# Overlap of the last batch's attention tail with FFN block 0, exchange of the FFN's PSUM banks, and a new order of the opening loads

A Trainium2 kernel in raw Bass, reviewed for correctness before it was run.

## The reference

~~~python
import numpy as np
import jax
import jax.numpy as jnp
def _softmax(x, axis=-1):
    return jax.nn.softmax(x, axis=axis)
def _gelu(x):
    return jax.nn.gelu(x, approximate=True)
def _silu(x):
    return jax.nn.silu(x)
def _sigmoid(x):
    return jax.nn.sigmoid(x)
def _layernorm(x, axis=-1, eps=1e-05):
    m = jnp.mean(x, axis=axis, keepdims=True)
    v = jnp.var(x, axis=axis, keepdims=True)
    return (x - m) / jnp.sqrt(v + eps)
def _scatter_add(tgt, idx, src, axis=0):
    return tgt.at[idx].add(src)
def _segment_sum(src, seg, n):
    return jax.ops.segment_sum(src, seg, n)
kernel_name = 'mk_decoder_postln_d1_seqx_r4_f02ba1'
def setup_inputs(seed: int=0):
    np.random.seed(seed)
    _w = jnp.asarray
    def _rec_inputs():
        import jax
        import jax.numpy as jnp
        _rk = jax.random.key(seed)
        x = 7.22e-05 + 1 * jax.random.normal(jax.random.fold_in(_rk, 1), (16, 256, 256), jnp.float32)
        _lenS = 256 - jax.random.randint(jax.random.fold_in(_rk, 7), (16,), 0, max(1, 256 // 4) + 1, jnp.int32)
        _lenS2 = 256 - jax.random.randint(jax.random.fold_in(_rk, 8), (16,), 0, max(1, 256 // 4) + 1, jnp.int32)
        _ctx_1024P = jax.random.normal(jax.random.fold_in(_rk, 11), (16, 16, 256), jnp.float32)
        _ctx_1024c = jax.random.dirichlet(jax.random.fold_in(_rk, 511), 0.3 * jnp.ones((16,), jnp.float32), (16, 256))
        _ctx_1024t = jnp.einsum('bsk,bkd->bsd', _ctx_1024c, _ctx_1024P)
        _ctx_1024t = _ctx_1024t * jax.lax.rsqrt(jnp.mean(jnp.square(_ctx_1024t)) + 1e-12) * 0.953939
        ctx_1024 = 4.13588e-05 + 0.999923 * (_ctx_1024t + 0.3 * jax.random.normal(jax.random.fold_in(_rk, 611), (16, 256, 256), jnp.float32))
        itok_BxSx2_0_63 = jax.random.randint(jax.random.fold_in(_rk, 12), (16, 256, 2), 0, 64, jnp.int32)
        return (x, ctx_1024, itok_BxSx2_0_63)
    x, ctx_1024, itok_BxSx2_0_63 = _rec_inputs()
    def _L0_attn_setup():
        import jax, jax.numpy as jnp
        import numpy as np
        NUM_HEADS = 32
        EPS = 1e-15
        key = jax.random.key(seed)
        k1, k2, k3, k4 = jax.random.split(key, 4)
        B, N, C = (8, 1024, 256)
        x = jax.random.normal(k1, (B, N, C), dtype=jnp.float32)
        qkv_weight = jax.random.normal(k2, (3 * C, C), dtype=jnp.float32) * C ** (-0.5)
        proj_weight = jax.random.normal(k3, (C, C), dtype=jnp.float32) * C ** (-0.5)
        proj_bias = jax.random.normal(k4, (C,), dtype=jnp.float32) * 0.01
        return {'x': x, 'qkv_weight': qkv_weight, 'proj_weight': proj_weight, 'proj_bias': proj_bias}
    _L0_attn_all = _L0_attn_setup()
    _L0_attn_in = {k: v for k, v in _L0_attn_all.items() if k in ('qkv_weight', 'proj_weight', 'proj_bias')}
    del _L0_attn_all
    def _L0_xattn_setup():
        import jax, jax.numpy as jnp
        import numpy as np
        ROPE_BASE = 100.0
        def _rope1d(tok, pos):
            D = tok.shape[-1]
            inv_freq = 1.0 / ROPE_BASE ** (jnp.arange(0, D, 2, dtype=jnp.float32) / D)
            ang = pos[..., None].astype(jnp.float32) * inv_freq
            cos = jnp.concatenate([jnp.cos(ang), jnp.cos(ang)], -1)[:, None]
            sin = jnp.concatenate([jnp.sin(ang), jnp.sin(ang)], -1)[:, None]
            x1, x2 = jnp.split(tok, 2, axis=-1)
            rot = jnp.concatenate([-x2, x1], -1)
            return tok * cos.astype(tok.dtype) + rot * sin.astype(tok.dtype)
        def _rope2d(tok, pos):
            t_y, t_x = jnp.split(tok, 2, axis=-1)
            return jnp.concatenate([_rope1d(t_y, pos[..., 0]), _rope1d(t_x, pos[..., 1])], -1)
        key0 = jax.random.key(seed)
        ks = jax.random.split(key0, 10)
        B, Nq, Nk, C, H = (4, 512, 512, 256, 16)
        s = 1.0 / np.sqrt(C)
        return {'query': jax.random.normal(ks[0], (B, Nq, C), jnp.float32), 'key': jax.random.normal(ks[1], (B, Nk, C), jnp.float32), 'value': jax.random.normal(ks[2], (B, Nk, C), jnp.float32), 'qpos': jax.random.randint(ks[3], (B, Nq, 2), 0, 64), 'kpos': jax.random.randint(ks[4], (B, Nk, 2), 0, 64), 'Wq': jax.random.normal(ks[5], (C, C), jnp.float32) * s, 'Wk': jax.random.normal(ks[6], (C, C), jnp.float32) * s, 'Wv': jax.random.normal(ks[7], (C, C), jnp.float32) * s, 'Wo': jax.random.normal(ks[8], (C, C), jnp.float32) * s, 'bo': jax.random.normal(ks[9], (C,), jnp.float32) * 0.01}
    _L0_xattn_all = _L0_xattn_setup()
    _L0_xattn_in = {k: v for k, v in _L0_xattn_all.items() if k in ('Wq', 'Wk', 'Wv', 'Wo', 'bo')}
    del _L0_xattn_all
    def _L0_ffn_setup():
        import jax, jax.numpy as jnp
        import numpy as np
        D_MODEL, D_FF, RANK = (256, 1024, 64)
        B, S = (4, 1024)
        key = jax.random.key(seed)
        ks = jax.random.split(key, 7)
        return {'x': jax.random.normal(ks[0], (B, S, D_MODEL), dtype=jnp.float32), 'U1': jax.random.normal(ks[1], (D_MODEL, RANK), dtype=jnp.float32) * 0.02, 'V1': jax.random.normal(ks[2], (RANK, D_FF), dtype=jnp.float32) * 0.02, 'b1': jnp.zeros((D_FF,), dtype=jnp.float32), 'U2': jax.random.normal(ks[3], (D_FF, RANK), dtype=jnp.float32) * 0.02, 'V2': jax.random.normal(ks[4], (RANK, D_MODEL), dtype=jnp.float32) * 0.02, 'b2': jnp.zeros((D_MODEL,), dtype=jnp.float32)}
    _L0_ffn_all = _L0_ffn_setup()
    _L0_ffn_in = {k: v for k, v in _L0_ffn_all.items() if k in ('U1', 'V1', 'b1', 'U2', 'V2', 'b2')}
    del _L0_ffn_all
    return {'x': x, 'ctx_1024': ctx_1024, 'itok_BxSx2_0_63': itok_BxSx2_0_63, 'L0_attn_qkv_weight': _L0_attn_in['qkv_weight'], 'L0_attn_proj_weight': _L0_attn_in['proj_weight'], 'L0_attn_proj_bias': _L0_attn_in['proj_bias'], 'L0_xattn_Wq': _L0_xattn_in['Wq'], 'L0_xattn_Wk': _L0_xattn_in['Wk'], 'L0_xattn_Wv': _L0_xattn_in['Wv'], 'L0_xattn_Wo': _L0_xattn_in['Wo'], 'L0_xattn_bo': _L0_xattn_in['bo'], 'L0_ffn_U1': _L0_ffn_in['U1'], 'L0_ffn_V1': _L0_ffn_in['V1'], 'L0_ffn_b1': _L0_ffn_in['b1'], 'L0_ffn_U2': _L0_ffn_in['U2'], 'L0_ffn_V2': _L0_ffn_in['V2'], 'L0_ffn_b2': _L0_ffn_in['b2']}
def reference(x, ctx_1024, itok_BxSx2_0_63, L0_attn_qkv_weight, L0_attn_proj_weight, L0_attn_proj_bias, L0_xattn_Wq, L0_xattn_Wk, L0_xattn_Wv, L0_xattn_Wo, L0_xattn_bo, L0_ffn_U1, L0_ffn_V1, L0_ffn_b1, L0_ffn_U2, L0_ffn_V2, L0_ffn_b2):
    import jax
    import jax.numpy as jnp
    def _L0_attn_ref(x, qkv_weight, proj_weight, proj_bias):
        import jax, jax.numpy as jnp
        import numpy as np
        NUM_HEADS = 32
        EPS = 1e-15
        B, N, C = x.shape
        H = NUM_HEADS
        D = C // H
        qkv = jax.nn.relu(jnp.einsum('bnc,oc->bno', x, qkv_weight))
        qkv = qkv.reshape(B, N, 3, H, D)
        q, k, v = (qkv[:, :, 0], qkv[:, :, 1], qkv[:, :, 2])
        v_pad = jnp.concatenate([v, jnp.ones((B, N, H, 1), dtype=v.dtype)], axis=-1)
        vk = jnp.einsum('bnhe,bnhd->bhed', v_pad.astype(jnp.float32), k.astype(jnp.float32))
        vk_q = jnp.einsum('bhed,bnhd->bnhe', vk, q.astype(jnp.float32))
        proj_input = (vk_q[..., :D] / (vk_q[..., D:] + EPS)).astype(qkv.dtype)
        proj_input = proj_input.reshape(B, N, C)
        y = jnp.einsum('bnc,oc->bno', proj_input, proj_weight) + proj_bias
        return y
    def _L0_xattn_ref(query, key, value, qpos, kpos, Wq, Wk, Wv, Wo, bo):
        import jax, jax.numpy as jnp
        import numpy as np
        ROPE_BASE = 100.0
        def _rope1d(tok, pos):
            D = tok.shape[-1]
            inv_freq = 1.0 / ROPE_BASE ** (jnp.arange(0, D, 2, dtype=jnp.float32) / D)
            ang = pos[..., None].astype(jnp.float32) * inv_freq
            cos = jnp.concatenate([jnp.cos(ang), jnp.cos(ang)], -1)[:, None]
            sin = jnp.concatenate([jnp.sin(ang), jnp.sin(ang)], -1)[:, None]
            x1, x2 = jnp.split(tok, 2, axis=-1)
            rot = jnp.concatenate([-x2, x1], -1)
            return tok * cos.astype(tok.dtype) + rot * sin.astype(tok.dtype)
        def _rope2d(tok, pos):
            t_y, t_x = jnp.split(tok, 2, axis=-1)
            return jnp.concatenate([_rope1d(t_y, pos[..., 0]), _rope1d(t_x, pos[..., 1])], -1)
        B, Nq, C = query.shape
        H = 16
        D = C // H
        scale = D ** (-0.5)
        q = (query @ Wq.T).reshape(B, Nq, H, D).transpose(0, 2, 1, 3)
        k = (key @ Wk.T).reshape(B, key.shape[1], H, D).transpose(0, 2, 1, 3)
        v = (value @ Wv.T).reshape(B, value.shape[1], H, D).transpose(0, 2, 1, 3)
        q = _rope2d(q.astype(jnp.float16), qpos).astype(jnp.float32)
        k = _rope2d(k.astype(jnp.float16), kpos).astype(jnp.float32)
        scores = jnp.einsum('bhqd,bhkd->bhqk', q, k) * scale
        attn = jax.nn.softmax(scores, axis=-1)
        x = jnp.einsum('bhqk,bhkd->bhqd', attn, v)
        x = x.transpose(0, 2, 1, 3).reshape(B, Nq, C)
        return x @ Wo.T + bo
    def _L0_ffn_ref(x, U1, V1, b1, U2, V2, b2):
        import jax, jax.numpy as jnp
        import numpy as np
        D_MODEL, D_FF, RANK = (256, 1024, 64)
        B, S = (4, 1024)
        P = jnp.einsum('bsd,dr->bsr', x, U1)
        H = jax.nn.gelu(jnp.einsum('bsr,rf->bsf', P, V1) + b1)
        Q = jnp.einsum('bsf,fr->bsr', H, U2)
        return jnp.einsum('bsr,rd->bsd', Q, V2) + b2
    x = _layernorm(x + _L0_attn_ref(x, L0_attn_qkv_weight, L0_attn_proj_weight, L0_attn_proj_bias), axis=-1)
    x = _layernorm(x + _L0_xattn_ref(x, ctx_1024, ctx_1024, itok_BxSx2_0_63, itok_BxSx2_0_63, L0_xattn_Wq, L0_xattn_Wk, L0_xattn_Wv, L0_xattn_Wo, L0_xattn_bo), axis=-1)
    x = _layernorm(x + _L0_ffn_ref(x, L0_ffn_U1, L0_ffn_V1, L0_ffn_b1, L0_ffn_U2, L0_ffn_V2, L0_ffn_b2), axis=-1)
    return x
_drawn_inputs = setup_inputs
def setup_inputs(seed=0):
    import zlib
    import numpy as np
    out = dict(_drawn_inputs(seed))
    spreads = {'L0_ffn_b1': (0.0, 0.8), 'L0_ffn_b2': (0.0, 0.8)}
    factors = {'L0_attn_proj_bias': 7.435,
     'L0_xattn_bo': 6.253,
     'L0_ffn_U1': 8.0,
     'L0_ffn_V1': 8.0,
     'L0_ffn_U2': 8.0,
     'L0_ffn_V2': 8.0}
    for name, (base, spread) in spreads.items():
        noise = np.random.default_rng([zlib.crc32(name.encode()), seed]).standard_normal(out[name].shape)
        drawn = base * np.exp(spread * noise) if base else spread * noise
        out[name] = jnp.asarray(drawn.astype(out[name].dtype))
    for name, factor in factors.items():
        out[name] = (out[name] * factor).astype(out[name].dtype)
    return out
~~~

## The kernel before

This version passed the check below.

Parts that the change does not touch are left out, as marked.

~~~python
from contextlib import ExitStack
import numpy as np
import concourse.bass as bass
from concourse import mybir
F32 = mybir.dt.float32
F32R = mybir.dt.float32r
F16 = mybir.dt.float16
I32 = mybir.dt.int32
U32 = mybir.dt.uint32
ALU = mybir.AluOpType
ACT = mybir.ActivationFunctionType
AX = mybir.AxisListType
P = 128
B, T, C = 16, 256, 256
TT = T // P
CC = C // P
H1, D1 = 32, 8
G1 = P // D1
H2, D2 = 16, 16
HG = 6
NG = -(-H2 // HG)
QR = HG * D2
HEADS = [h for g in range(CC) for h in range(8 * g, 8 * g + HG)] + [h for h in range(H2) if h % 8 >= HG]
NQ = 8
HC = 4
HP = 32
VW = P + G1
R, F = 64, 1024
FB = 512
NFB = B * T // FB
NF = F // P
SCALE = float(D2) ** -0.5
LN_EPS = 1e-5
DEN_EPS = 1e-15
MAX_UNIT = 256.0
MAX_CLAMP = 1.6e7
MAGIC = 1.5 * 2.0 ** 23
TWO_PI = 2 * np.pi
PI_A = 6.28125
PI_B = float(np.float32(np.float32((TWO_PI - PI_A) * 2 ** 20).round() / 2 ** 20))
PI_C = float(np.float32(TWO_PI - PI_A - PI_B))
HALF_PI = float(np.float32(np.pi / 2))
PI_LOW = 3.1415925
# ... lines 44 to 46 left out
def build(nc, a):
    ctx = ExitStack()
    with ctx:
        def sb(name, shape, dt=F32):
            return ctx.enter_context(nc.sbuf_tensor(name, shape, dt))
        def pb(name, shape, dt=F32):
            return ctx.enter_context(nc.psum_tensor(name, shape, dt))
        def sem(name):
            return ctx.enter_context(nc.semaphore(name))
# ... lines 56 to 147 left out
        SC = [pb(f"SC{i}", [P, HC, T]) for i in range(2)]
        FR = [pb(f"FR{i}", [P, 512]) for i in range(2)]
        BK = [pb(f"BK{i}", [P, 512]) for i in range(2)]
# ... lines 151 to 198 left out
        N_W_REST = 9
        N_ONES, N_ZEROS = 3, 7
        N_K_DMA = H2
        LAST = B - 1
        def flat(ap):
            return ap.rearrange("p a b -> p (a b)")
        stages = (early[:, 8 * T:8 * T + 3 * CC * C], early[:, 14 * T:16 * T], x2b_flat[:, 0:2 * T],
                  x2b_flat[:, 2 * T:4 * T])
        split = [(st, flat(tiles[0][:]), flat(tiles[1][:]))
                 for st, tiles in zip(stages, (w_qkv1, w_v2, w_k2, w_q2))]
        split += [(stage_v1, w_v1[0][:], w_v1[1][:]), (stage_d2, w_d2[0][:], w_d2[1][:])]
        N_STAGED = [16, 16, 16, 16, 32, 32]
        N_MAIN = 4
        block = ctx.enter_context(nc.Block())
        @block.sync
        def _(sp):
            def load_x(m, par):
                wait(sp, s_xs, m - 1)
                sp.dma_start(x_fm[:, par], a["x_fm"][bass.ds(m, 1)].rearrange("o p c t -> (o p) c t")
                             ).then_inc(s_x_fm[par], 16)
                wait(sp, s_cs, m - 1)
                sp.dma_start(c_fm[:, par], a["c_fm"][bass.ds(m, 1)].rearrange("o p c t -> (o p) c t")
                             ).then_inc(s_c_fm[par], 16)
                wait(sp, s_xb, m - 1)
                sp.dma_start(x_tm[:, par], a["x_tm"][bass.ds(m, 1)].rearrange("o p c t -> (o p) c t")
                             ).then_inc(s_x_tm[par], 16)
            def place_k(n, par):
                wait_apart(sp, s_k_rope, n + 1)
                wait(sp, s_s2_mm, NQ * (n - 1))
                for i, h in enumerate(HEADS):
                    src, dst = D2 * (h % 8), D2 * (i % HG)
                    sp.dma_start(k_blk[par][dst:dst + D2, i, :], k_rope[src:src + D2, par, h // 8, :]
                                 ).then_inc(s_k_placed[par], 16)
            def stage_in(k, dst, name):
                sp.dma_start(dst, a[name]).then_inc(s_stage[k], 16)
            stage_in(0, split[0][0], "w_qkv1")
            load_x(0, 0)
            for c in range(2):
                sp.dma_start(pos[64 * c:64 * c + 64], a["pos"][c].unsqueeze(0).broadcast_to([4, B, T])
                             ).then_inc(s_pos, 16)
            sp.dma_start(vk_mask[:], a["vk_mask"]).then_inc(s_front_const, 16)
            stage_in(1, split[1][0], "w_v2")
            sp.dma_start(ident[:], a["ident"]).then_inc(s_front_const, 16)
            sp.dma_start(w_p1[:], a["w_p1"]).then_inc(s_w_rest, 16)
            stage_in(2, split[2][0], "w_k2")
            stage_in(3, split[3][0], "w_q2")
            load_x(1, 1)
            for dst, name in ((w_o2, "w_o2"), (w_u1, "w_u1"), (w_u2, "w_u2"), (b_ff1, "b_ff1")):
                sp.dma_start(dst[:], a[name]).then_inc(s_w_rest, 16)
            for h in range(2):
                stage_in(4, stage_v1[R * h:R * h + R], "w_v1")
                stage_in(5, stage_d2[R * h:R * h + R], "w_d2")
            sp.wait_ge(s_tab, 3)
            for half_, what in ((0, 0), (1, 0)):
                for c in range(2):
                    sp.dma_start(a["rope"][0, c, half_].rearrange("f (b t) -> (f b) t", b=B),
                                 tab[64 * c:64 * c + 64, what]).then_inc(s_tab_out, 16)
            for half_, what in ((0, 2), (1, 1)):
                for c in range(2):
                    sp.dma_start(a["rope"][1, c, half_].rearrange("f (b t) -> (f b) t", b=B),
                                 tab[64 * c:64 * c + 64, what]).then_inc(s_tab_out, 16)
            sp.wait_ge(s_tab_out, 16 * 8)
            for i, dst in enumerate((cos_t, sin_t)):
                sp.dma_start(dst[:], a["rope"][i].rearrange("c h f n -> (c h f) n").unsqueeze(0)
                             .broadcast_to([8, D2, B * T])).then_inc(s_tab_in, 16)
            sp.wait_ge(s_zeros, N_ZEROS)
            place_k(0, 0)
            def keep(p, par):
# ... lines 267 to 269 left out
                wait_apart(sp, s_x2_out, 16 * (p + 1))
            def step(b, par, ahead=True, tail=True):
                if ahead:
                    load_x(b + 2, par)
                place_k(b + 1, 1 - par)
                if tail:
                    keep(b - 1, 1 - par)
            step(0, 0, tail=False)
            with sp.Fori(0, 6) as i:
                step(2 * i + 1, 1)
# ... lines 280 to 284 left out
            def fetch(i, h):
                sp.dma_start(x2_blk[:, h], a["x2"][bass.ds(2 * i + h, 1)].rearrange("o p t c -> (o p) t c")
                             ).then_inc(s_x2_in[h], 16)
            def ffn_block(i, more=True):
                for h in range(2):
                    if more:
# ... lines 291 to 305 left out
        def _(pool):
            def split_in(m, h, par, src, dst, loaded, used, s_hi, s_lo):
                wait(pool, loaded[par], 16 * (h + 1))
                wait_apart(pool, *used)
                hi, lo, x = flat(dst[0][:]), flat(dst[1][:]), flat(src[:, par])
                pool.tensor_scalar(hi, x, 1.0, 0.0, ALU.mult, ALU.add).then_inc(s_hi, 1)
                pool.wait_ge(s_hi, m + 1)
                pool.tensor_tensor(lo, x, hi.bitcast(F32), ALU.subtract).then_inc(s_lo, 1)
            def split_x(m, h, par):
                split_in(m, h, par, x_fm, xs_fm, s_x_fm, (s_q1_mm, m), s_x_hi, s_xs)
            def split_c(m, h, par):
                split_in(m, h, par, c_fm, cs_fm, s_c_fm, (s_v2_mm, m), s_c_hi, s_cs)
            def residual_bias(m, h, par):
                pool.wait_ge(s_x_tm[par], 16 * (h + 1))
                wait(pool, s_proj_ev, m)
                pool.tensor_tensor(xb_tm[:], x_tm[:, par], b_p1[:].unsqueeze(1).broadcast_to([P, TT, C]),
                                   ALU.add).then_inc(s_xb, 1)
            def rope_k(n, h, par):
                cos, sin = (t[:, bass.ds(n * T, T)].unsqueeze(1).broadcast_to([P, CC, T]) for t in (cos_t, sin_t))
# ... lines 325 to 329 left out
                pool.wait_ge(s_k_part, 2 * n + 2)
                pool.tensor_tensor(k_rope[:, par], k_cos[:], k_sin[:], ALU.add).then_inc(s_k_rope, 1)
            def rstd1(n):
                pool.wait_ge(s_ve1, n + 1)
                pool.tensor_tensor(rs1[:], ve1[:], minus_half[:], ALU.pow).then_inc(s_rs1, 1)
            def residual2(n, par):
                pool.wait_ge(s_x1, 2 * n + 2)
                wait(pool, s_wo_ev, n - 1)
                pool.tensor_tensor(x1b[:, par], x1_tm[:], b_o2[:].unsqueeze(1).broadcast_to([P, TT, C]),
                                   ALU.add).then_inc(s_x1b, 1)
            def norm2(p):
                pool.wait_ge(s_ve2, 2 * p + 2)
                pool.tensor_tensor(rs2[:], ve2[:], minus_half[:], ALU.pow).then_inc(s_rs2, 1)
                wait_apart(pool, s_rs2, p + 1)
                for t in range(TT):
                    pool.tensor_scalar(x2_tm[:, t], y2[:, t], nm2[:, t:t + 1], rs2[:, t:t + 1],
                                       ALU.add, ALU.mult).then_inc(s_x2, 1)
            def keep_x2(p, par):
                pool.wait_ge(s_x2, 2 * p + 2)
                if isinstance(p, int):
                    wait(pool, s_x2_out, 16 * (p - 1))
                pool.tensor_tensor(x2b[:, par], x2_tm[:],
                                   b_ff2[:].unsqueeze(1).broadcast_to([P, TT, C]), ALU.add).then_inc(s_x2b, 1)
            def step(b, h, h_ahead, par, front=True, tail=True, ahead=True):
                if front:
                    rope_k(b + 1, h, 1 - par)
# ... lines 356 to 373 left out
            for i in range(2):
                pool.memset(v_aug[i][:], 1.0).then_inc(s_ones, 1)
                pool.memset(k_blk[i][0:QR].bitcast(F32), 0.0).then_inc(s_zeros, 1)
            pool.wait_ge(s_w_rest, 16 * N_W_REST)
            pool.wait_ge(s_half, 1)
            residual_bias(0, 0, 0)
# ... lines 380 to 386 left out
            for k in (4, 5):
                pool.wait_ge(s_w_hi, k + 1)
                src, hi, lo = split[k]
                pool.tensor_tensor(lo, src, hi.bitcast(F32), ALU.subtract).then_inc(s_ff_lo, 1)
            step(0, 0, 1, 0, tail=False)
            with pool.Fori(0, 6) as i:
                step(2 * i + 1, i + 1, i + 1, 1)
                step(2 * i + 2, i + 1, i + 2, 0)
            step(B - 3, (B - 2) // 2, (B - 1) // 2, 1)
            step(B - 2, (B - 1) // 2, None, 0, ahead=False)
            step(LAST, None, None, 1, front=False, ahead=False)
            norm2(LAST)
            keep_x2(LAST, 1)
            def norm3(i):
                for h in range(2):
                    pool.wait_ge(s_ve3, 4 * i + 2 * h + 2)
                    pool.tensor_tensor(rs3[:, h], ve3[:, h], minus_half[:], ALU.pow).then_inc(s_rs3, 1)
                    wait_apart(pool, s_rs3, 2 * i + h + 1)
                    if not isinstance(i, int) or i > 0:
                        wait_apart(pool, s_out[h], 16 * i)
                    for t in range(TT):
                        pool.tensor_scalar(y_out[:, h, t], y3[:, h, t], nm3[:, h, t:t + 1], rs3[:, h, t:t + 1],
                                           ALU.add, ALU.mult).then_inc(s_y, 1)
            norm3(0)
            with pool.Fori(1, NFB) as i:
                norm3(i)
        @block.scalar
        def _(act):
            act.dma_start(ident16[:], a["ident16"]).then_inc(s_w_rest, 16)
            act.dma_start(freq[:], a["freq"]).then_inc(s_pos, 16)
            act.dma_start(shift_rows[QR:P, :], a["shift_rows"]).then_inc(s_pos, 16)
            for dst, name in ((b_p1, "b_p1"), (b_o2, "b_o2"), (b_ff2, "b_ff2")):
                act.dma_start(dst[:], a[name].unsqueeze(0).broadcast_to([P, C])).then_inc(s_w_rest, 16)
            def weights_hi(k):
                act.wait_ge(s_stage[k], N_STAGED[k])
                src, hi, _ = split[k]
                act.activation(hi, src, ACT.Copy).then_inc(s_w_hi, 1)
            weights_hi(0)
            act.wait_ge(s_ang, 8)
            act.activation(tab[:, 0], red[:, 1], ACT.Sin).then_inc(s_tab, 1)
            act.activation(tab[:, 1], red[:, 0], ACT.Sin).then_inc(s_tab, 1)
            act.activation(tab[:, 2], red[:, 0], ACT.Sin, scale=-1.0).then_inc(s_tab, 1)
            act.preload_act_table(ACT.Exp)
            for k in range(1, N_MAIN):
                weights_hi(k)
            act.wait_ge(s_ones, N_ONES)
            def ev_q1(n):
                act.wait_ge(s_q1_mm, n + 1)
                act.activation(q1_fm[:].rearrange("p c t -> p (c t)"), FR[0][:], ACT.Relu).then_inc(s_q1_ev, 1)
            def ev_kv1(n, t):
                act.wait_ge(s_kv1_mm, 2 * n + t + 1)
                act.activation(kv1_tm[:, t, :, 0:P], (FR[1], BK[1])[t][:].rearrange("p (c e) -> p c e", e=P),
                               ACT.Relu).then_inc(s_kv1_ev, 1)
            def ev_v2(n, par):
                act.wait_ge(s_v2_mm, n + 1)
                act.activation(v_aug[par][:, :, :, 0:D2],
                               BK[0][:].rearrange("p (t h d) -> p t h d", t=TT, h=H2),
                               ACT.Copy).then_inc(s_v2_ev, 1)
            def ev_k2(n):
                act.wait_ge(s_k2_mm, n + 1)
                wait(act, s_k_rope, n)
                act.activation(flat(k16[:]), BK[0][:], ACT.Copy).then_inc(s_k2_ev, 1)
            def ev_q2(n):
                act.wait_ge(s_q2_mm, n + 1)
                wait(act, s_q_rope, n)
                act.activation(flat(q16[:]), FR[1][:], ACT.Copy).then_inc(s_q2_ev, 1)
            def ev_pv(b):
                act.wait_ge(s_pv_mm, NQ * (b + 1))
                act.activation(o_fm[:, 2:4].rearrange("p q t -> p (q t)"), BK[1][:], ACT.Copy).then_inc(s_pv_ev, 1)
            def ev_lint(n):
                act.wait_ge(s_lint_mm, n + 1)
                act.activation(lin_fm[:].rearrange("p c t -> p (c t)"), FR[0][:], ACT.Copy).then_inc(s_lint_ev, 1)
            def ev_att(p):
                act.wait_ge(s_att_mm, p + 1)
                act.activation(att_fm[:].rearrange("p c t -> p (c t)"), BK[0][:], ACT.Copy).then_inc(s_attt_ev, 1)
            def ev_x1(n):
                act.wait_ge(s_x1t_mm, n + 1)
                act.activation(flat(x1_fm[0][:]), FR[0][:], ACT.Copy).then_inc(s_x1_hi, 1)
            def ev_x2t(p):
                act.wait_ge(s_x2t_mm, p + 1)
                act.activation(x2_fm[:].rearrange("p c t -> p (c t)"), FR[0][:], ACT.Copy).then_inc(s_x2t_ev, 1)
            def ev_p(p):
                act.wait_ge(s_p_mm, p + 1)
                act.activation(p_hi[R:P], FR[0][R:P, 0:T], ACT.Copy).then_inc(s_p_hi, 1)
                act.activation(p_fm[0:R, bass.ds(p * T, T)], FR[0][0:R, 0:T], ACT.Copy).then_inc(s_p_hi, 1)
            def exp_chunk(b, j):
                act.wait_ge(s_s2_mm, NQ * b + j + 1)
                wait(act, s_pv_mm, NQ * b + j - 3)
                act.activation(probs[:, j % 4], SC[j % 2][:], ACT.Exp, scale=SCALE).then_inc(s_exp, 1)
            def step(b, par, front=True, tail=True):
                if front:
                    ev_k2(b + 1)
# ... lines 479 to 481 left out
                if tail:
                    ev_att(b - 1)
                if front:
                    ev_v2(b + 1, 1 - par)
                    ev_lint(b + 1)
                for j in range(NQ):
                    exp_chunk(b, j)
                    if j == 4 and front:
                        ev_x1(b + 1)
                    if j == 6:
                        if front:
                            ev_q2(b + 1)
                        if tail:
                            ev_x2t(b - 1)
                if tail:
                    ev_p(b - 1)
                ev_pv(b)
            act.sem_inc(s_x2t_ev, 1)
            ev_kv1(0, 0)
            ev_kv1(0, 1)
            ev_q1(0)
            ev_k2(0)
            ev_v2(0, 0)
            ev_lint(0)
            ev_x1(0)
            ev_q2(0)
            for k in range(N_MAIN, len(split)):
                weights_hi(k)
            act.wait_ge(s_tab_out, 16 * 8)
            act.wait_ge(s_w_lo, N_MAIN)
            act.wait_ge(s_ff_lo, 2)
            step(0, 0, tail=False)
            with act.Fori(0, 7) as i:
                step(2 * i + 1, 1)
                step(2 * i + 2, 0)
            step(LAST, 1, front=False)
            ev_att(LAST)
            ev_x2t(LAST)
            ev_p(LAST)
            act.sem_inc(s_gelu, 4)
            def gelu(i, f):
                wait(act, s_u2_mm, NF * i + f + 1)
                act.wait_ge(s_h_mm, NF * i + f + 1)
                act.activation(gel[:, f % 4], SC[f % 4 // 2][:].rearrange("p h t -> p (h t)")[
                    :, FB * (f % 2):FB * (f % 2) + FB], ACT.Gelu_apprx_tanh,
                    bias=b_ff1[:, f:f + 1]).then_inc(s_gelu, 1)
            def ev_qf(i):
                act.wait_ge(s_u2_mm, NF * i + NF + 4)
                act.activation(qf_fm[0][:], BK[0][:], ACT.Copy).then_inc(s_qf_hi, 1)
            for f in range(NF):
                gelu(0, f)
            with act.Fori(1, NFB) as i:
                for f in range(NF):
                    if f == 1:
                        ev_qf(i - 1)
                    gelu(i, f)
            ev_qf(NFB - 1)
        @block.vector
        def _(dve):
            dve.wait_ge(s_pos, 16 * 4)
            dve.tensor_copy(ang[:], pos[:]).then_inc(s_ang, 1)
            dve.wait_ge(s_ang, 1)
            dve.tensor_scalar(ang[:], ang[:], freq[:, 0:1], None, ALU.mult).then_inc(s_ang, 1)
            dve.wait_ge(s_ang, 2)
            for k, quarter in enumerate((0.0, 0.25)):
                dve.tensor_scalar(turns[:, k], ang[:], 1.0 / TWO_PI, quarter, ALU.mult, ALU.add)
            dve.memset(nmax[:], 0.0).then_inc(s_ang, 1)
            dve.wait_ge(s_ang, 3)
            dve.tensor_scalar(turns[:], turns[:], MAGIC, -MAGIC, ALU.add, ALU.add).then_inc(s_ang, 1)
            dve.wait_ge(s_ang, 4)
            dve.scalar_tensor_tensor(red[:], turns[:], -PI_A, ang[:].unsqueeze(1).broadcast_to([P, 2, T]),
                                     ALU.mult, ALU.add).then_inc(s_ang, 1)
            dve.wait_ge(s_ang, 5)
            dve.scalar_tensor_tensor(red[:], turns[:], -PI_B, red[:], ALU.mult, ALU.add).then_inc(s_ang, 1)
            dve.wait_ge(s_ang, 6)
            dve.scalar_tensor_tensor(red[:], turns[:], -PI_C, red[:], ALU.mult, ALU.add).then_inc(s_ang, 1)
            dve.wait_ge(s_ang, 7)
            dve.tensor_scalar(red[:, 0], red[:, 0], PI_LOW, -PI_LOW, ALU.min, ALU.max)
            dve.tensor_scalar(red[:, 1], red[:, 1], HALF_PI, None, ALU.add).then_inc(s_red, 1)
            dve.wait_ge(s_red, 1)
            dve.tensor_scalar(red[:, 1], red[:, 1], PI_LOW, -PI_LOW, ALU.min, ALU.max).then_inc(s_ang, 1)
            def weights_lo(k):
                dve.wait_ge(s_w_hi, k + 1)
                src, hi, lo = split[k]
                dve.tensor_tensor(lo, src, hi.bitcast(F32), ALU.subtract).then_inc(s_w_lo, 1)
            for k in range(N_MAIN):
                weights_lo(k)
# ... lines 569 to 579 left out
            def lin(n):
                den = [FR[t][:, 0:CC * VW].rearrange("p (c e) -> p c e", c=CC) for t in range(TT)]
                for t in range(TT):
                    dve.wait_ge(s_lin_mm, 2 * n + t + 1)
                    dve.tensor_scalar(den1[:, t], den[t][:, :, P:VW], DEN_EPS, None, ALU.add).then_inc(s_lin_den, 1)
                dve.wait_ge(s_lin_den, 3 * n + 2)
                dve.reciprocal(rden1[:], den1[:]).then_inc(s_lin_den, 1)
# ... lines 587 to 627 left out
            def stats1(n):
                stats(y1, (s_proj_ev, n + 1), st1, s_st1, mv1, s_mv1, 2 * n)
                dve.tensor_scalar(ve1[:], mv1[:, :, 1], LN_EPS, None, ALU.add).then_inc(s_ve1, 1)
            def norm1(n):
                dve.wait_ge(s_rs1, n + 1)
                wait(dve, s_x1b, n)
                for t in range(TT):
                    dve.tensor_scalar(x1_tm[:, t], y1[:, t], mv1[:, t, 0:1], rs1[:, t:t + 1],
                                      ALU.subtract, ALU.mult).then_inc(s_x1, 1)
            def ev_x1(n):
                dve.wait_ge(s_x1_hi, n + 1)
                dve.tensor_tensor(flat(x1_fm[1][:]), FR[0][:], flat(x1_fm[0][:]).bitcast(F32), ALU.subtract
                                  ).then_inc(s_x1t_ev, 1)
            def ev_p(p):
                dve.wait_ge(s_p_hi, 2 * p + 2)
                dve.tensor_tensor(p_fm[R:P, bass.ds(p * T, T)], FR[0][R:P, 0:T], p_hi[R:P].bitcast(F32),
                                  ALU.subtract).then_inc(s_p_ev, 1)
            def row_max(b, c):
                t, q = c // HC, c % HC
# ... lines 647 to 649 left out
            def shift(b):
# ... lines 651 to 657 left out
                dve.scalar_tensor_tensor(out[:, :, HG:2 * HG], out[:, :, 0:HG], -MAX_UNIT, src,
                                         ALU.mult, ALU.add).then_inc(s_shift, 1)
            def ev_shift(b, par):
                dve.wait_ge(s_shift_mm, b + 1)
# ... lines 662 to 664 left out
            def ev_pv(b):
                dve.wait_ge(s_pv_mm, NQ * b + NQ // 2)
                dve.tensor_copy(o_fm[:, 0:2].rearrange("p q t -> p (q t)"), BK[0][:]).then_inc(s_pv_ev, 1)
            def att_norm(p):
                o = [BK[t][:].rearrange("p (h r) -> p h r", r=HP) for t in range(TT)]
# ... lines 670 to 682 left out
            def stats2(p):
                stats(y2, (s_wo_ev, p + 1), st2, s_st2, mv2, s_mv2, 2 * p)
                dve.tensor_scalar(ve2[:], mv2[:, :, 1], LN_EPS, None, ALU.add).then_inc(s_ve2, 1)
                dve.tensor_scalar(nm2[:], mv2[:, :, 0], -1.0, None, ALU.mult).then_inc(s_ve2, 1)
            def step(b, par, front=True, tail=True):
                for c in range(NQ):
                    row_max(b, c)
# ... lines 690 to 714 left out
                if tail:
                    ev_p(b - 1)
            vk(0)
            lin(0)
            k_halves(0)
            add1(0)
            stats1(0)
            norm1(0)
            ev_x1(0)
            dve.wait_ge(s_tab_in, 32)
            rope_q(0, 0)
            dve.sem_inc(s_p_ev, 1)
            dve.wait_ge(s_ff_lo, 2)
            step(0, 0, tail=False)
            with dve.Fori(0, 7) as i:
                step(2 * i + 1, 1)
                step(2 * i + 2, 0)
            step(LAST, 1, front=False)
            att_norm(LAST)
            add2(LAST, 1)
            stats2(LAST)
            ev_p(LAST)
            dve.sem_inc(s_qf_ev, 1)
            dve.sem_inc(s_y3, 2)
            def ffn_block(i):
                dve.wait_ge(s_qf_hi, i + 1)
                dve.tensor_tensor(qf_fm[1][:], BK[0][:], qf_fm[0][:].bitcast(F32), ALU.subtract
                                  ).then_inc(s_qf_ev, 1)
                for h in range(2):
                    dve.wait_ge(s_ff_mm, 2 * i + h + 1)
                    dve.wait_ge(s_x2_in[h], 16 * (i + 1))
                    if not isinstance(i, int) or i > 0:
                        dve.wait_ge(s_y, 4 * i - 2 + 2 * h)
                    dve.tensor_tensor(y3[:, h], FR[h][:].rearrange("p (t c) -> p t c", t=TT), x2_blk[:, h], ALU.add
                                      ).then_inc(s_y3, 1)
                for h in range(2):
                    stats(y3[:, h], (s_y3, 2 * i + h + 3), st3[:, h], s_st3, mv3[:, h], s_mv3, 4 * i + 2 * h)
                    dve.tensor_scalar(ve3[:, h], mv3[:, h, :, 1], LN_EPS, None, ALU.add).then_inc(s_ve3, 1)
                    dve.tensor_scalar(nm3[:, h], mv3[:, h, :, 0], -1.0, None, ALU.mult).then_inc(s_ve3, 1)
            ffn_block(0)
            with dve.Fori(1, NFB) as i:
                ffn_block(i)
        @block.tensor
        def _(pe):
            def product(out, lhs, rhs):
                for c in range(CC):
                    for k, (i, j) in enumerate(((0, 0), (0, 1), (1, 0))):
                        mm = pe.matmul(out, lhs(i, c), rhs(j, c), start=(c + k == 0), stop=(c + k == CC + 1))
                return mm
            def feature_major(out, w, col, x):
                for o in range(CC):
                    mm = product(out[:, o * T:(o + 1) * T],
                                 lambda i, c: w[i][:, c, col + o * P:col + (o + 1) * P], lambda i, c: x[i][:, c])
                return mm
            def q1(n):
                wait(pe, s_x1t_ev, n)
                wait(pe, s_p_ev, n - 1)
                feature_major(FR[0], w_qkv1, 0, xs_fm).then_inc(s_q1_mm, 1)
            def kv1(n, t):
                if t == 0:
                    pe.wait_ge(s_xs, n + 1)
                    wait(pe, s_q2_ev, n)
                else:
                    wait(pe, s_att_ev, 2 * (n - 1))
                product((FR[1], BK[1])[t][:], lambda i, c: xs_fm[i][:, c, t * P:(t + 1) * P],
                        lambda i, c: w_qkv1[i][:, c, C:3 * C]).then_inc(s_kv1_mm, 1)
            def v2(n, tail):
                if tail:
# ... lines 783 to 785 left out
                for t in range(TT):
                    mm = product(BK[0][:, t * C:(t + 1) * C], lambda i, c: cs_fm[i][:, c, t * P:(t + 1) * P],
                                 lambda i, c: w_v2[i][:, c])
                mm.then_inc(s_v2_mm, 1)
            def k2(n):
# ... lines 791 to 793 left out
                else:
                    wait(pe, s_pv_ev, 2 * (n - 1))
                feature_major(BK[0], w_k2, 0, cs_fm).then_inc(s_k2_mm, 1)
            def vk(n):
                pe.wait_ge(s_kv1_ev, 2 * n + 2)
# ... lines 799 to 834 left out
            def q2(n):
                pe.wait_ge(s_x1t_ev, n + 1)
                pe.wait_ge(s_proj_ev, n + 1)
                feature_major(FR[1], w_q2, 0, x1_fm).then_inc(s_q2_mm, 1)
            def scores1(b, c, h, par):
                t, q = c // HC, c % HC
# ... lines 841 to 874 left out
            def pv(b, j, par, front):
# ... lines 876 to 889 left out
                mm.then_inc(s_pv_mm, 1)
            def o_t(p, t, front=False):
                pe.wait_ge(s_pv_ev, 2 * p + 2)
                if front and t == 0:
# ... lines 894 to 896 left out
                mm.then_inc(s_ot_mm, 1)
            def att_t(p):
                pe.wait_ge(s_att_ev, 2 * p + 2)
                turn(BK[0], att_tm, s_att_mm)
            def wo(p, t):
                if t == 0:
                    pe.wait_ge(s_attt_ev, p + 1)
                mm = project(BK[1], att_fm, w_o2, t)
                if t == TT - 1:
                    mm.then_inc(s_wo_mm, 1)
            def x2_t(p, front):
                pe.wait_ge(s_x2, 2 * p + 2)
                if front:
                    pe.wait_ge(s_x1t_ev, p + 3)
                else:
                    pe.wait_ge(s_x1t_ev, B)
                    pe.wait_ge(s_p_ev, p + 1)
                turn(FR[0], x2_tm, s_x2t_mm)
            def p_ff(p):
                pe.wait_ge(s_x2t_ev, p + 2)
                for c in range(CC):
# ... lines 918 to 920 left out
                mm.then_inc(s_p_mm, 1)
            def step(b, h, par, front=True, tail=True):
                n, p = b + 1, b - 1
                scores1(b, 0, h, par)
# ... lines 925 to 960 left out
                for j in range(2, NQ):
                    if j == 7:
                        if front:
                            q2(n)
                        if tail:
                            x2_t(p, front)
                    scores2(b, j, par)
                    pv(b, j - 2, par, front)
                    if j == 2 and tail:
                        wo(p, 1)
                    if j == 4 and front:
                        x1_t(n)
                if tail:
                    p_ff(p)
                pv(b, NQ - 2, par, front)
                pv(b, NQ - 1, par, front)
            pe.wait_ge(s_w_lo, 1)
            kv1(0, 0)
            kv1(0, 1)
            q1(0)
            pe.wait_ge(s_w_lo, N_MAIN)
            k2(0)
            vk(0)
            lin(0, 0)
            lin(0, 1)
            v2(0, False)
            pe.wait_ge(s_front_const, 32)
            lin_t(0)
            pe.wait_ge(s_w_rest, 16 * N_W_REST)
            for t in range(TT):
                proj1(0, t)
            x1_t(0)
            q2(0)
            step(0, 0, 0, tail=False)
            with pe.Fori(0, 7) as i:
                step(2 * i + 1, i, 1)
                step(2 * i + 2, i + 1, 0)
            step(LAST, LAST // 2, 1, front=False)
            o_t(LAST, 1)
            o_t(LAST, 0)
            att_t(LAST)
            wo(LAST, 0)
            wo(LAST, 1)
            x2_t(LAST, False)
            p_ff(LAST)
            pe.sem_inc(s_u2_mm, 4)
            pe.wait_ge(s_ff_lo, 2)
            pe.wait_ge(s_p_ev, B + 1)
            def h_ff(i, f):
                wait_apart(pe, s_gelu, NF * i + f + 1)
                out = SC[f % 4 // 2][:].rearrange("p h t -> p (h t)")[:, FB * (f % 2):FB * (f % 2) + FB]
                for k in range(2):
                    mm = pe.matmul(out, w_v1[k][:, f * P:(f + 1) * P], p_fm[:, bass.ds(i * FB, FB)],
                                   start=(k == 0), stop=(k == 1))
                mm.then_inc(s_h_mm, 1)
            def u2_ff(i, f):
                for k in range(2):
                    pe.wait_ge(s_gelu, NF * i + f + k + 5)
                    if f + k == 0:
                        pe.wait_ge(s_qf_ev, i + 1)
                    pe.matmul(BK[0][R * k:R * k + R, :], w_u2[:, f + k], gel[:, (f + k) % 4],
                              start=(f == 0), stop=(f == NF - 2)).then_inc(s_u2_mm, 1)
            def v2_ff(i):
                pe.wait_ge(s_qf_ev, i + 2)
                for h in range(2):
                    pe.wait_ge(s_y3, 2 * i + h + 1)
                    for t in range(TT):
                        tok = slice((2 * h + t) * P, (2 * h + t + 1) * P)
                        for k, (a_, b_) in enumerate(((0, 0), (0, 1), (1, 0))):
                            mm = pe.matmul(FR[h][:, t * C:(t + 1) * C], qf_fm[a_][:, tok], w_d2[b_][:],
                                           start=(k == 0), stop=(k == 2))
                    mm.then_inc(s_ff_mm, 1)
            def ffn_block(i, first=False):
                for f in range(0, NF, 2):
                    h_ff(i, f)
                    h_ff(i, f + 1)
                    if f == 2 and not first:
                        v2_ff(i - 1)
                    if f >= 2:
                        u2_ff(i, f - 2)
                u2_ff(i, NF - 2)
            ffn_block(0, first=True)
            with pe.Fori(1, NFB) as i:
                ffn_block(i)
            v2_ff(NFB - 1)
def kernel(**inputs):
    import concourse.bacc as bacc
    from concourse.bass_utils import run_bass_kernel_spmd
    def chunks(w):
        return np.ascontiguousarray(w.reshape(-1, P, w.shape[1]).transpose(1, 0, 2))
    get = {k: np.asarray(v) for k, v in inputs.items()}
    x, c = get["x"], get["ctx_1024"]
    rows, heads = np.arange(P), np.arange(G1)
    vk_mask = np.concatenate([rows[:, None] // D1 == rows[None] // D1, rows[:, None] // D1 == heads[None]], 1)
    shift_rows = np.zeros((P - QR, H2), np.float16)
    for h in range(H2):
        shift_rows[h % HG, h] = MAX_UNIT
        shift_rows[HG + h % HG, h] = 1.0
    by_group = [D2 * h + d for h in HEADS for d in range(D2)]
    inv_freq = np.float32(1.0) / np.float32(100.0) ** (np.arange(0, 8, 2, dtype=np.float32) / np.float32(8))
    arrays = {
        "x_fm": x.reshape(B, T, CC, P).transpose(0, 3, 2, 1),
        "c_fm": c.reshape(B, T, CC, P).transpose(0, 3, 2, 1),
        "x_tm": x.reshape(B, TT, P, C).transpose(0, 2, 1, 3),
        "pos": get["itok_BxSx2_0_63"].transpose(2, 0, 1),
        "w_qkv1": chunks(get["L0_attn_qkv_weight"].T).reshape(P, -1),
        "w_p1": chunks(get["L0_attn_proj_weight"].T),
        "w_q2": chunks(get["L0_xattn_Wq"].T).reshape(P, -1),
# ... lines 1069 to 1072 left out
        "w_v1": get["L0_ffn_V1"],
        "w_u2": chunks(get["L0_ffn_U2"]),
        "w_d2": get["L0_ffn_V2"],
        "b_ff1": get["L0_ffn_b1"].reshape(NF, P).T,
        "b_p1": get["L0_attn_proj_bias"],
        "b_o2": get["L0_xattn_bo"],
# ... lines 1079 to 1083 left out
        "freq": np.tile(np.repeat(inv_freq, B), 2).reshape(P, 1).astype(np.float32),
# ... lines 1085 to 1087 left out
    aps = {k: nc.dram_tensor(f"in_{k}", v.shape, mybir.dt.from_np(v.dtype), kind="ExternalInput").ap()
           for k, v in arrays.items()}
    aps["rope"] = nc.dram_tensor("rope_tables", (2, 2, 2, 4, B * T), F16, kind="Internal").ap()
    aps["x2"] = nc.dram_tensor("x2_kept", (B, P, TT, C), F32, kind="Internal").ap()
    aps["out"] = nc.dram_tensor("out_0", (B, P, TT, C), F32, kind="ExternalOutput").ap()
# ... lines 1093 to 1097 left out
~~~

## The change

The change fills the gap between the decoder loop and the FFN. Block 0 of the FFN needs only batches 0 and 1, so its up-projections, GELUs and down-projections are interleaved on PE and ACT with the attention transpose, output projection, norm-2 transpose and low-rank projection of the last batch. The down-projection accumulator moves to `FR[1]` and the block output to `BK[h]`, so that the accumulator does not meet the `BK` and `FR[0]` banks that the tail uses. The position and frequency loads are issued first, so that the rope tables start sooner.

~~~diff
--- before.py
+++ after.py
@@ -230,13 +230,13 @@
                     sp.dma_start(k_blk[par][dst:dst + D2, i, :], k_rope[src:src + D2, par, h // 8, :]
                                  ).then_inc(s_k_placed[par], 16)
             def stage_in(k, dst, name):
                 sp.dma_start(dst, a[name]).then_inc(s_stage[k], 16)
-            stage_in(0, split[0][0], "w_qkv1")
-            load_x(0, 0)
             for c in range(2):
                 sp.dma_start(pos[64 * c:64 * c + 64], a["pos"][c].unsqueeze(0).broadcast_to([4, B, T])
                              ).then_inc(s_pos, 16)
+            stage_in(0, split[0][0], "w_qkv1")
+            load_x(0, 0)
             sp.dma_start(vk_mask[:], a["vk_mask"]).then_inc(s_front_const, 16)
             stage_in(1, split[1][0], "w_v2")
             sp.dma_start(ident[:], a["ident"]).then_inc(s_front_const, 16)
             sp.dma_start(w_p1[:], a["w_p1"]).then_inc(s_w_rest, 16)
@@ -411,11 +411,11 @@
             with pool.Fori(1, NFB) as i:
                 norm3(i)
         @block.scalar
         def _(act):
-            act.dma_start(ident16[:], a["ident16"]).then_inc(s_w_rest, 16)
             act.dma_start(freq[:], a["freq"]).then_inc(s_pos, 16)
             act.dma_start(shift_rows[QR:P, :], a["shift_rows"]).then_inc(s_pos, 16)
+            act.dma_start(ident16[:], a["ident16"]).then_inc(s_w_rest, 16)
             for dst, name in ((b_p1, "b_p1"), (b_o2, "b_o2"), (b_ff2, "b_ff2")):
                 act.dma_start(dst[:], a[name].unsqueeze(0).broadcast_to([P, C])).then_inc(s_w_rest, 16)
             def weights_hi(k):
                 act.wait_ge(s_stage[k], N_STAGED[k])
@@ -514,11 +514,8 @@
             with act.Fori(0, 7) as i:
                 step(2 * i + 1, 1)
                 step(2 * i + 2, 0)
             step(LAST, 1, front=False)
-            ev_att(LAST)
-            ev_x2t(LAST)
-            ev_p(LAST)
             act.sem_inc(s_gelu, 4)
             def gelu(i, f):
                 wait(act, s_u2_mm, NF * i + f + 1)
                 act.wait_ge(s_h_mm, NF * i + f + 1)
@@ -526,11 +523,18 @@
                     :, FB * (f % 2):FB * (f % 2) + FB], ACT.Gelu_apprx_tanh,
                     bias=b_ff1[:, f:f + 1]).then_inc(s_gelu, 1)
             def ev_qf(i):
                 act.wait_ge(s_u2_mm, NF * i + NF + 4)
-                act.activation(qf_fm[0][:], BK[0][:], ACT.Copy).then_inc(s_qf_hi, 1)
-            for f in range(NF):
+                act.activation(qf_fm[0][:], FR[1][:], ACT.Copy).then_inc(s_qf_hi, 1)
+            gelu(0, 0)
+            gelu(0, 1)
+            ev_att(LAST)
+            for f in range(2, 6):
                 gelu(0, f)
+            ev_x2t(LAST)
+            gelu(0, 6)
+            gelu(0, 7)
+            ev_p(LAST)
             with act.Fori(1, NFB) as i:
                 for f in range(NF):
                     if f == 1:
                         ev_qf(i - 1)
@@ -737,16 +741,16 @@
             dve.sem_inc(s_qf_ev, 1)
             dve.sem_inc(s_y3, 2)
             def ffn_block(i):
                 dve.wait_ge(s_qf_hi, i + 1)
-                dve.tensor_tensor(qf_fm[1][:], BK[0][:], qf_fm[0][:].bitcast(F32), ALU.subtract
+                dve.tensor_tensor(qf_fm[1][:], FR[1][:], qf_fm[0][:].bitcast(F32), ALU.subtract
                                   ).then_inc(s_qf_ev, 1)
                 for h in range(2):
                     dve.wait_ge(s_ff_mm, 2 * i + h + 1)
                     dve.wait_ge(s_x2_in[h], 16 * (i + 1))
                     if not isinstance(i, int) or i > 0:
                         dve.wait_ge(s_y, 4 * i - 2 + 2 * h)
-                    dve.tensor_tensor(y3[:, h], FR[h][:].rearrange("p (t c) -> p t c", t=TT), x2_blk[:, h], ALU.add
+                    dve.tensor_tensor(y3[:, h], BK[h][:].rearrange("p (t c) -> p t c", t=TT), x2_blk[:, h], ALU.add
                                       ).then_inc(s_y3, 1)
                 for h in range(2):
                     stats(y3[:, h], (s_y3, 2 * i + h + 3), st3[:, h], s_st3, mv3[:, h], s_mv3, 4 * i + 2 * h)
                     dve.tensor_scalar(ve3[:, h], mv3[:, h, :, 1], LN_EPS, None, ALU.add).then_inc(s_ve3, 1)
@@ -997,16 +1001,10 @@
                 step(2 * i + 2, i + 1, 0)
             step(LAST, LAST // 2, 1, front=False)
             o_t(LAST, 1)
             o_t(LAST, 0)
-            att_t(LAST)
-            wo(LAST, 0)
-            wo(LAST, 1)
-            x2_t(LAST, False)
-            p_ff(LAST)
             pe.sem_inc(s_u2_mm, 4)
             pe.wait_ge(s_ff_lo, 2)
-            pe.wait_ge(s_p_ev, B + 1)
             def h_ff(i, f):
                 wait_apart(pe, s_gelu, NF * i + f + 1)
                 out = SC[f % 4 // 2][:].rearrange("p h t -> p (h t)")[:, FB * (f % 2):FB * (f % 2) + FB]
                 for k in range(2):
@@ -1017,30 +1015,48 @@
                 for k in range(2):
                     pe.wait_ge(s_gelu, NF * i + f + k + 5)
                     if f + k == 0:
                         pe.wait_ge(s_qf_ev, i + 1)
-                    pe.matmul(BK[0][R * k:R * k + R, :], w_u2[:, f + k], gel[:, (f + k) % 4],
+                    pe.matmul(FR[1][R * k:R * k + R, :], w_u2[:, f + k], gel[:, (f + k) % 4],
                               start=(f == 0), stop=(f == NF - 2)).then_inc(s_u2_mm, 1)
             def v2_ff(i):
                 pe.wait_ge(s_qf_ev, i + 2)
                 for h in range(2):
                     pe.wait_ge(s_y3, 2 * i + h + 1)
                     for t in range(TT):
                         tok = slice((2 * h + t) * P, (2 * h + t + 1) * P)
                         for k, (a_, b_) in enumerate(((0, 0), (0, 1), (1, 0))):
-                            mm = pe.matmul(FR[h][:, t * C:(t + 1) * C], qf_fm[a_][:, tok], w_d2[b_][:],
+                            mm = pe.matmul(BK[h][:, t * C:(t + 1) * C], qf_fm[a_][:, tok], w_d2[b_][:],
                                            start=(k == 0), stop=(k == 2))
                     mm.then_inc(s_ff_mm, 1)
-            def ffn_block(i, first=False):
+            def ffn_block(i):
                 for f in range(0, NF, 2):
                     h_ff(i, f)
                     h_ff(i, f + 1)
-                    if f == 2 and not first:
+                    if f == 4:
                         v2_ff(i - 1)
                     if f >= 2:
                         u2_ff(i, f - 2)
                 u2_ff(i, NF - 2)
-            ffn_block(0, first=True)
+            pe.wait_ge(s_p_ev, 3)
+            h_ff(0, 0)
+            h_ff(0, 1)
+            att_t(LAST)
+            h_ff(0, 2)
+            h_ff(0, 3)
+            wo(LAST, 0)
+            wo(LAST, 1)
+            u2_ff(0, 0)
+            h_ff(0, 4)
+            h_ff(0, 5)
+            u2_ff(0, 2)
+            x2_t(LAST, False)
+            h_ff(0, 6)
+            h_ff(0, 7)
+            u2_ff(0, 4)
+            p_ff(LAST)
+            u2_ff(0, 6)
+            pe.wait_ge(s_p_ev, B + 1)
             with pe.Fori(1, NFB) as i:
                 ffn_block(i)
             v2_ff(NFB - 1)
 def kernel(**inputs):
~~~

## The check

The check is the build for the chip, then a run in the instruction-level simulator with its race detector on. The run must end, and the outputs must be finite and agree with the reference within bounds. The ways it can end:

A. it passes
B. a data race: two accesses to the same memory (SBUF, PSUM or DRAM) that nothing orders, a PSUM bank conflict among them
C. a semaphore race: a wait that different increments can meet, or an increment or clear that is not ordered with a wait and can change what the wait sees
D. deadlock or hang: instructions wait on each other for ever, whether the build finds the cycle, the simulator stops, or the run times out
E. NaN or inf turns up in an output or on the way
F. wrong values: finite, but they differ from the reference by more than the check allows
G. a read of memory that was never written or still holds another tile's data, or an access out of bounds
H. the build refuses the kernel: no space, an operand or instruction that the hardware rules do not allow, or a check of the builder such as low-precision accumulation
I. the chip stops the program with an error

## The review, before the run

**Waits across the new interleave (highest risk).** Four engines now share the region after `step(LAST, ...)`, while the DVE order there is unchanged: `att_norm(LAST)`, `add2(LAST, 1)`, `stats2(LAST)`, `ev_p(LAST)`, `dve.sem_inc(s_qf_ev, 1)`, `dve.sem_inc(s_y3, 2)`.

PE now runs `h_ff(0,0)`, `h_ff(0,1)`, `att_t`, `h_ff(0,2)`, `h_ff(0,3)`, `wo`, `wo`, `u2_ff(0,0)`, and `p_ff(LAST)` comes much later.

- `h_ff(0,0..3)` wait for `s_gelu` at 1 to 4, and `act.sem_inc(s_gelu, 4)` covers them.
- `gelu(0,0..3)` wait for `s_u2_mm` at 1 to 4, and `pe.sem_inc(s_u2_mm, 4)` covers them.
- `att_t(LAST)` waits for `s_att_ev >= 32` from `att_norm(LAST)`, which needs only the two `o_t`. `ev_att(LAST)` then releases `wo`.
- `u2_ff(0,0)` with `k = 0` waits for `s_gelu >= 5`, which `gelu(0,0)` meets. It then executes `pe.wait_ge(s_qf_ev, i + 1)`, that is `s_qf_ev >= 1`.

The only increments of `s_qf_ev` shown are the DVE `sem_inc` and the one in the DVE's `ffn_block`. Both stand after `ev_p(LAST)` in the DVE stream.

`ev_p(LAST)` starts with `dve.wait_ge(s_p_hi, 2 * p + 2)`, which is 32. ACT gives two per batch, so batches 0 to 14 leave 30, and the last two come from ACT's `ev_p(LAST)`. That waits for `s_p_mm >= 16`, which PE raises in `p_ff(LAST)`, behind `u2_ff(0,0)` on the same engine.

The cycle is PE `u2_ff(0,0)` → DVE `sem_inc(s_qf_ev, 1)` → DVE `ev_p(LAST)` → ACT `ev_p(LAST)` → PE `p_ff(LAST)` → PE `u2_ff(0,0)`.

ACT stops as well: `gelu(0,4)` needs `s_u2_mm >= 5`, and the value stays at 4. Before the change `p_ff(LAST)` preceded every `u2_ff`, so the priming increment could come last on DVE. The cycle would open if `sem_inc(s_qf_ev, 1)` stood before `ev_p(LAST)`.

The left-out DVE lines could hide another increment. An earlier one would make `v2_ff`'s `s_qf_ev >= i + 2` pass one block too soon, so this is unlikely.

**PSUM up to that point.** The `SC` banks are free for `h_ff` once the last `pv` has consumed the exponentials of `LAST`. That `s_exp` wait is in left-out lines but was needed before too. `att_t` uses `BK[0]` and `wo` uses `BK[1]`, as before. `FR[1]` has no shown use in the tail.

The two `u2_ff` groups lie on partitions 0–63 and 64–127 of one bank. The Trainium skill's PSUM page ties the clearing of written-bits to bank and 32-partition quadrant, so neither start clears the other's group.

**`p_fm`.** `pe.wait_ge(s_p_ev, 3)` is one priming increment plus batches 0 and 1, which are exactly the 512 columns of block 0. ACT's rows are ordered through DVE's `s_p_hi` wait. The `LAST` columns are disjoint.

**Steady loop.** `v2_ff(i - 1)` at `f == 4` follows `u2_ff(i, 0)`, which already waits for the split out of `FR[1]`. `ev_qf(i - 1)` at `f == 1` needs only u2 matmuls of block `i - 1`, all issued earlier. The writers and readers of `BK[h]` and `FR[1]` were exchanged consistently on PE, ACT and DVE. No cycle is found here.

**Opening loads.** The four `s_pos` increments and the nine of `s_w_rest` keep their totals, and the waits ask for the full counts. Changing the issue order is safe.

**Numerics, shapes, build rules.** Operand shapes and dtypes are unchanged; only bank names differ.

**Least trust:** `pe.wait_ge(s_qf_ev, i + 1)` in `u2_ff(0, 0)`, against the place of `dve.sem_inc(s_qf_ev, 1)`.

Chances: A 3%, B 2%, C 1%, D 92%, E 0.3%, F 0.7%, G 0.4%, H 0.4%, I 0.2%.

Forecast: D

## The result

The version deadlocked.

~~~text
DeadlockException: Deadlock detected!
simulate(): machine quiescent with 15 timeline(s) still parked — deadlock:
  core 0 I-1012: parked on SemWait { wait: SyncWait { sync_type: semaphore, id: 160, ant_name: Some("s_u2_mm"), wait_mode: sem_ge_imm, wait_value: Some(5), wait_reg: None }, receive_overhead_ns: 4 }
  core 0 I-1637: parked on SemWait { wait: SyncWait { sync_type: semaphore, id: 135, ant_name: Some("s_p_hi"), wait_mode: sem_ge_imm, wait_value: Some(32), wait_reg: None }, receive_overhead_ns: 7 }
  core 0 I-1638: parked on DeviceAcquire { device: Engine { engine: DVE, component: WAIT_STAGE }, role: OTHER, parts: DeviceParts { mask: 65535, mode: 0 } }
  core 0 I-2802: parked on DeviceAcquire { device: Engine { engine: PE, component: WAIT_STAGE }, role: OTHER, parts: DeviceParts { mask: 65535, mode: 0 } }
  core 0 I-2802: parked on SemWait { wait: SyncWait { sync_type: semaphore, id: 182, ant_name: Some("s_qf_ev"), wait_mode: sem_ge_imm, wait_value: Some(1), wait_reg: None }, receive_overhead_ns: 29 }
  core 0 I-2804: parked on DeviceAcquire { device: Engine { engine: PE, component: WAIT_STAGE }, role: OTHER, parts: DeviceParts { mask: 65535, mode: 0 } }
  core 0 I-2806: parked on DeviceAcquire { device: Engine { engine: PE, component: WAIT_STAGE }, role: OTHER, parts: DeviceParts { mask: 65535, mode: 0 } }
  core 0 I-2997: parked on SemWait { wait: SyncWait { sync_type: semaphore, id: 183, ant_name: Some("s_y3"), wait_mode: sem_ge_reg, wait_value: None, wait_reg: Some("SP_tmp_299") }, receive_overhead_ns: 0 }
  core 0 I-636: parked on SemWait { wait: SyncWait { sync_type: semaphore, id: 202, ant_name: Some("s_ve3"), wait_mode: sem_ge_imm, wait_value: Some(2), wait_reg: None }, receive_overhead_ns: 35 }
  core 0 I-638: parked on DeviceAcquire { device: Engine { engine: Pool, component: WAIT_STAGE }, role: OTHER, parts: DeviceParts { mask: 65535, mode: 0 } }
  Core 0: DVE waits for ACT, ACT waits for PE, PE waits for DVE.
  The program has branches, so an instruction said to be still to come may never run.
  Core 0: DVE is stuck at I-1637 (TensorTensor, kernel.py:647): s_p_hi (Sem135) is 30 and must be >= 32. ACT I-1026 (Activation, kernel.py:470) would add 1, but comes 9 instructions after I-1012, where ACT is stuck; 1 more instruction would add to it.
  Core 0: ACT is stuck at I-1012 (EventSemaphore, just before kernel.py:522): s_u2_mm (Sem160) is 4 and must be >= 5. PE I-2802 (Matmult, kernel.py:1019) would add 1, but PE is stuck at it; 15 more instructions would add to it.
[cut]
~~~

## The repair

A later version passed the same check. Against the failing version:

~~~diff
--- before.py
+++ after.py
@@ -728,24 +728,24 @@
             dve.wait_ge(s_tab_in, 32)
             rope_q(0, 0)
             dve.sem_inc(s_p_ev, 1)
             dve.wait_ge(s_ff_lo, 2)
             step(0, 0, tail=False)
             with dve.Fori(0, 7) as i:
                 step(2 * i + 1, 1)
                 step(2 * i + 2, 0)
             step(LAST, 1, front=False)
+            dve.sem_inc(s_qf_ev, 1)
+            dve.sem_inc(s_y3, 2)
             att_norm(LAST)
             add2(LAST, 1)
             stats2(LAST)
             ev_p(LAST)
-            dve.sem_inc(s_qf_ev, 1)
-            dve.sem_inc(s_y3, 2)
             def ffn_block(i):
                 dve.wait_ge(s_qf_hi, i + 1)
                 dve.tensor_tensor(qf_fm[1][:], FR[1][:], qf_fm[0][:].bitcast(F32), ALU.subtract
                                   ).then_inc(s_qf_ev, 1)
                 for h in range(2):
                     dve.wait_ge(s_ff_mm, 2 * i + h + 1)
                     dve.wait_ge(s_x2_in[h], 16 * (i + 1))
                     if not isinstance(i, int) or i > 0:
                         dve.wait_ge(s_y, 4 * i - 2 + 2 * h)
~~~

## Which parts matter

Each of these was run through the same check:

- only the part of the repair at lines 737 to 737 (from `att_norm(LAST)`) of the failing version: failed with a data race ("RaceCondition: Single-core race (core 0) / WRITE(x_tm) without proper synchronization with prior op WRITE(x_tm) that updates s_x2_in0 to 16, but this WRITE only waited on s_x2_in0 >= 0. Both are SDMA packets (numbered per (queue, engine) ring, over the whole run, in the order their producers registered them): prior is packets on HWDGE queue of SP (qSPDynamicHW) engines 0,1,2,3,4,5,6,7,8,9,10,11,12,13,14,15 (#347 on engine 0); current is packets on HWDGE queue of SP (qSPDynamicHW) engines 0,1,2,3,4,5,6,7,8,9,10,11,12,13,14,15 (#349 on engine 0): same ring")
- only the part of the repair at lines 741 to 742 (from `dve.sem_inc(s_qf_ev, 1)`) of the failing version: deadlocked, as before

## Why

**Code order on the three engines**

On PE, after `step(LAST, ...)`, come `h_ff(0, 0)`, `h_ff(0, 1)`, `att_t(LAST)`, `h_ff(0, 2)`, `h_ff(0, 3)` and the two `wo`. Then comes `u2_ff(0, 0)`, and only much later `p_ff(LAST)`. Inside `u2_ff(0, 0)`, `k = 0` executes `pe.wait_ge(s_qf_ev, i + 1)`, which asks for 1.

On DVE come `att_norm(LAST)`, `add2(LAST, 1)`, `stats2(LAST)` and `ev_p(LAST)`. Only then comes `dve.sem_inc(s_qf_ev, 1)`, which would meet that wait.

On ACT come `gelu(0, 0)`, `gelu(0, 1)`, `ev_att(LAST)`, `gelu(0, 2)` to `gelu(0, 5)`, `ev_x2t(LAST)`, `gelu(0, 6)`, `gelu(0, 7)` and last `ev_p(LAST)`.

**The cycle**

- PE stops at I-2802 on `s_qf_ev >= 1`. The increment is on DVE, behind `ev_p(LAST)`.
- DVE stops at I-1637, in `ev_p(LAST)`, on `dve.wait_ge(s_p_hi, 2 * p + 2)`. With `p = 15` that is 32. Batches 0 to 14 gave two each, so the value is 30. The last two come from ACT's `ev_p(LAST)`.
- ACT stops at I-1012 on `s_u2_mm >= 5`. This is `wait(act, s_u2_mm, NF * i + f + 1)` with `i = 0`, `f = 4`. The value is the 4 from `pe.sem_inc(s_u2_mm, 4)`, and the fifth increment is on I-2802 itself.

A second path lies behind the first. ACT's `ev_p(LAST)` needs `s_p_mm >= 16` from `p_ff(LAST)`, which PE has behind `u2_ff(0, 0)`. Pool, on `s_ve3 >= 2`, and SP, on `s_y3`, only wait downstream.

Before the change `p_ff(LAST)` stood ahead of every `u2_ff`, so DVE could prime `s_qf_ev` last. The change moved the consumer forward and left the priming increment where it was.

**The repair**

It moves `dve.sem_inc(s_qf_ev, 1)` and `dve.sem_inc(s_y3, 2)` to just after `step(LAST, 1, front=False)`. PE's wait then no longer depends on `ev_p(LAST)`.

This is a cure. The priming increment licenses the first write of the down-projection accumulator, now `FR[1]`. No tail code shown uses that bank: `ev_p` reads `FR[0]` and `att_norm` reads `BK`. The early `s_y3` is safe for `BK[h]`, because the first `v2_ff` stands in the loop after `pe.wait_ge(s_p_ev, B + 1)`, which follows DVE's whole tail.

The two halves were run apart.

- **Insertion alone:** the deadlock is replaced by a data race between two SDMA writes of `x_tm` tied to `s_x2_in0`. The increments then happen twice, so `s_y3` starts at 4 instead of 2. The likely path is that SP, which waits on `s_y3`, issues a `fetch` before DVE has consumed the previous one. SP's wait lines and the storage of `x2_blk` are left out, so this step is inferred.
- **Deletion alone:** it deadlocks, since nothing shown then primes `s_qf_ev`.

Both halves are therefore needed.

Moving only `dve.sem_inc(s_qf_ev, 1)` should also open the cycle, since `s_y3` is not part of it (not run). The bank exchange and the new load order have no part in the tool's cycle, and both stay in the passing version.

## On a chip

The fault would hang the chip too: three in-order instruction streams wait on each other's semaphores, and no timing lets one go first. This rests on the code, and on the Trainium skill's "Debugging Trainium Hangs", which lists an unsatisfiable set of semaphore waits among the causes of kernel hangs. No chip run is shown.

## The review in hindsight

The forecast was right. The deciding step was to ask who raises `s_qf_ev` to 1 for `u2_ff(0,0)`, and to find that increment behind `ev_p(LAST)` in a DVE order that the change left alone, with `s_p_hi` at 30 against 32. The review also gave ACT's stop exactly: `gelu(0,4)` needs 5 and the value stays at 4.

One detail differs from the tool. The review's main cycle ran through ACT's `ev_p(LAST)` waiting for `p_ff(LAST)`. ACT never gets that far: it is held at `gelu(0,4)`, which the review gave beside its cycle, with "ACT stops as well". Both dependencies are in the code, and the same increment feeds both.

The review's remedy, the increment placed before `ev_p(LAST)`, agrees with the repair in direction. It spoke of the one increment standing elsewhere, not of a second one, and it noted that an extra early increment of `s_qf_ev` would let a wait of `v2_ff` pass too soon. The run of the insertion alone, which doubles `s_y3` as well, shows that the old increments must go at the same time.

## What to carry to other kernels

When work is moved ahead of a phase boundary, trace every wait in it to its increment, the one-off priming `sem_inc` included, and read what stands before that increment on its own engine. A priming increment placed last in a phase is a hidden barrier: here it did no harm until its consumer was interleaved into that phase. Before such an increment is moved earlier, check what its late place kept apart: which memory the waits on it guard, and whether any work it now precedes still uses that memory. Do not leave the old increment in place beside the new one, because an extra count can let a later wait pass early, and here that went with a data race.
